# A change to a kernel

A Trainium2 kernel in raw Bass. Each change is traced through the code before it is run; then its result is given, and at the end why.

## The inputs

From the reference program:

~~~python
kernel_name = 'mk_seq_preln_d2_jaxref_r8_10a7f3'
~~~

The reference program's inputs, by name, type and shape:

~~~text
L0_attn_x: float32 [4, 512, 256]
L0_attn_Wq: float32 [256, 256]
L0_attn_Wk: float32 [256, 256]
L0_attn_Wv: float32 [256, 256]
L0_attn_Wo: float32 [256, 256]
L0_ffn_W_up: float32 [1024, 256]
L0_ffn_W_gate: float32 [1024, 256]
L0_ffn_W_down: float32 [256, 1024]
L1_attn_w_qkv: float32 [768, 256]
L1_attn_b_qkv: float32 [768]
L1_attn_w_out: float32 [256, 256]
L1_attn_b_out: float32 [256]
L1_ffn_gate_w: float32 [16, 256]
L1_ffn_gate_b: float32 [16]
L1_ffn_w1_shared: float32 [256, 176]
L1_ffn_w2_shared: float32 [176, 256]
L1_ffn_w3_shared: float32 [256, 176]
L1_ffn_w1_routed: float32 [16, 256, 176]
L1_ffn_w2_routed: float32 [16, 176, 256]
L1_ffn_w3_routed: float32 [16, 256, 176]
~~~

## The kernel

This version passes the check below. Parts that the changes do not touch are left out, as marked.

~~~python
from contextlib import ExitStack
import concourse.bass as bass
from concourse import mybir
ALU = mybir.AluOpType
ACT = mybir.ActivationFunctionType
F32 = mybir.dt.float32
F32R = mybir.dt.float32r
BF16 = mybir.dt.bfloat16
X = mybir.AxisListType.X
P = 128
D = 256
KH = D // P
B, T = 4, 512
TJ = T // P
NTOK = B * T
NH, HD = 16, 16
NP = NH // 2
HS = 64
Q_LO, K_LO, AUX = 16, 32, 48
FF = 1024
FM = FF // P
# ... lines 22 to 26 left out
GROUP = 16
NEG = -1.0e30
EPS = 1e-5
TEPS = 1e-8
# ... lines 31 to 38 stand in the diff
LAG = 2
T_BANK, PO_BANK = 6, 7
LOGIT_BANK = PO_BANK
TURN_AT = ((0, 0), (1, 1), (2, 1), (3, 1))
def attention_order():
    order = []
    for s in range(-1, NP + LAG + 1):
        done = s - LAG - 1
# ... lines 47 to 61 left out
        if 0 <= s - LAG < NP:
            order.append(("value", s - LAG, TJ - 1))
    return order
ORDER = attention_order()
UNITS = [x for x in ORDER if x[0] in ("score", "scoreT")]
# ... lines 67 to 72 stand in the diff
def unit_slot(unit):
    return UNITS.index(unit) % 3
def load_expert_step(sp, wstage, u, slot, w1, w3, w2, done):
    ats = [w1[:, bass.ts(u, PAIR)], w3[:, bass.ts(u, PAIR)], w2[bass.ts(u, PAIR), :]]
# ... lines 77 to 83 stand in the diff
        def sem(name):
            return ctx.enter_context(nc.semaphore(name))
        ps = ctx.enter_context(nc.psum_tensor("ps", [P, 8, 512], F32))
        wq0 = sb("wq0", [P, 2, KH, 3 * D], F32R)
        wo0s = sb("wo0s", [P, 2, KH, D], F32R)
# ... lines 89 to 91 left out
        tup = sb("tup", [P, KH, FF], F32R)
        tgate = sb("tgate", [P, KH, FF], F32R)
        tdown = sb("tdown", [P, FM, D], F32R)
# ... lines 95 to 98 left out
        thalf = sb("thalf", [P, 3])
        tnhalf = sb("tnhalf", [P, 3])
# ... lines 101 to 105 left out
        ident = sb("ident", [P, P])
# ... lines 107 to 109 left out
        epsc = sb("epsc", [P, TJ])
        halfc = sb("halfc", [P, TJ])
        xin = sb("xin", [P, TJ, D])
        xres = sb("xres", [P, TJ, D])
        xn = sb("xn", [P, TJ, D])
        xt = sb("xt", [P, 2, KH, T], F32R)
        xt0 = sb("xt0", [P, 2, KH, T], F32R)
# ... lines 117 to 125 left out
        mv = sb("mv", [P, 2, TJ, 2])
        vareps = sb("vareps", [P, 2, TJ])
        rstd = sb("rstd", [P, 2, TJ])
# ... lines 129 to 135 left out
        score = sb("score", [P, TJ, LOGIT_PAD])
# ... lines 137 to 146 left out
        qk1 = big[:, 0:4096].rearrange("p (l m t) -> p l m t", l=2, m=4)
        ptr = big[:, 4096:8192].rearrange("p (l m t) -> p l m t", l=2, m=TJ)
        q1 = qv[:, 0:2 * T].rearrange("p (a t) -> p a t", a=2)
        q2 = qv[:, 2 * T:4 * T].rearrange("p (a t) -> p a t", a=2)
        v1 = qv[:, :].rearrange("p (l j n) -> p l j n", l=2, j=TJ)
# ... lines 152 to 157 stand in the diff
        split = sem("split")
# ... lines 159 to 165 stand in the diff
        x_loaded = sem("x_loaded")
        stats_done = [sem("stats0_done"), sem("stats_done")]
        aggr_done = [sem("aggr0_done"), sem("aggr_done")]
        vareps_done = [sem("vareps0_done"), sem("vareps_done")]
        rstd_done = [sem("rstd0_done"), sem("rstd_done")]
        xn_ready = [sem("xn0_ready"), sem("xn_ready")]
        xt0_psum = sem("xt0_psum")
        xt0_hi = sem("xt0_hi")
        xt0_lo = sem("xt0_lo")
        xt_psum = sem("xt_psum")
        xt_hi = sem("xt_hi")
        xt_lo = sem("xt_lo")
# ... lines 178 to 183 left out
        turn_read = sem("turn_read")
# ... lines 185 to 193 left out
        attn_psum = sem("attn_psum")
        x1_ready = sem("x1_ready")
# ... lines 196 to 201 left out
        x2_ready = sem("x2_ready")
# ... lines 203 to 218 left out
        bias_added = sem("bias_added")
# ... lines 220 to 226 stand in the diff
        probs_ready = sem("probs_ready")
        probt_psum = sem("probt_psum")
        probt_ready = sem("probt_ready")
        N_CONSTS = 12
# ... lines 231 to 233 left out
        UP, DOWN = 5, 7
        def staged(n):
            rows, cols = loads[n].shape
            c = rows // P
            return stage[:, n % 2, 0:c * cols].rearrange("p (c n) -> p c n", c=c)
# ... lines 239 to 241 left out
        def _(sp):
# ... lines 243 to 265 left out
            with sp.Fori(0, B - 1) as b:
                batch(b, True)
            batch(B - 1, False)
            sp.wait_ge(xt_psum, (B - 1) * 2 * NXT + 2 * XT_CTX + 2)
            load_expert_step(sp, wstage, 0, 0, w1, w3, w2, first_loaded)
# ... lines 271 to 279 stand in the diff
            pool.memset(mask_k[:], 0.0).then_inc(const_zero, 1)
            pool.memset(epsc[:], EPS).then_inc(consts, 1)
            pool.memset(halfc[:], -0.5).then_inc(consts, 1)
            pool.wait_ge(const_zero, 4)
            for m in (ident, identb):
                pool.affine_select(out=m[:], in_=m[:], compare_op=ALU.not_equal, fill=1.0, base=0,
                                   pattern=[[-1, P]], channel_multiplier=1).then_inc(consts, 1)
            pool.affine_select(out=mask_q[:], in_=mask_q[:], compare_op=ALU.is_ge, fill=NEG, base=0,
# ... lines 288 to 293 stand in the diff
            pool.memset(ka[P // 2:P, :, :].bitcast(F32), 0.0).then_inc(consts, 1)
            pool.wait_ge(consts, 9)
            pool.memset(kb[0:P // 2, :, :].bitcast(F32), 0.0).then_inc(consts, 1)
# ... lines 297 to 307 stand in the diff
                    loaded(pool, n)
# ... lines 309 to 315 stand in the diff
                    pool.wait_ge(scale_step, 4 * k + 1)
                    pool.tensor_scalar(tscale[:, k:k + 1], abstot[:, k:k + 1], 1.0 / (FF * D), TEPS,
                                       ALU.mult, ALU.add).then_inc(scale_step, 1)
                    pool.wait_ge(scale_step, 4 * k + 2)
                    pool.tensor_scalar(thalf[:, k:k + 1], tscale[:, k:k + 1], 0.5, 0.0,
                                       ALU.mult, ALU.add).then_inc(scale_step, 1)
# ... lines 322 to 344 stand in the diff
                pool.memset(qkt[:, :, NH:2 * NH, AUX:AUX + 2].bitcast(F32), 1.0).then_inc(pads_ready, 1)
                pool.memset(qkt[:, :, NH:2 * NH, AUX + 2:HS].bitcast(F32), 0.0).then_inc(pads_ready, 1)
            def rest(b, more):
                rstd_of(b * 3 + 1, 1)
# ... lines 349 to 357 left out
                pool.tensor_tensor(xres[:], xres[:], bo[:].rearrange("p (a n) -> p a n", a=1).to_broadcast([P, TJ, D]),
                                   ALU.add).then_inc(bias_added, 1)
                if more:
                    pool.wait_ge(xt_psum, b * 2 * NXT + 2 * XT_CTX + 2)
                    pool.tensor_tensor(pfence[:], epsc[:, 0:1], epsc[:, 0:1], ALU.add)
# ... lines 363 to 369 stand in the diff
                rest(b, True)
            rest(B - 1, False)
        @block.vector
# ... lines 373 to 388 stand in the diff
                if bias is None:
                    dve.tensor_tensor(xt[:, 1, kh], bank, xt[:, 0, kh].bitcast(F32), ALU.subtract)\
                        .then_inc(xt_lo, 1)
# ... lines 392 to 402 stand in the diff
                dve.tensor_tensor(qkt[:, j, 0:NH, Q_LO:Q_LO + HD], bank[:, 0:NH],
                                  qkt[:, j, 0:NH, 0:HD].bitcast(F32), ALU.subtract).then_inc(qk_lo, 1)
                dve.tensor_tensor(qkt[:, j, NH:2 * NH, K_LO:K_LO + HD], bank[:, NH:2 * NH],
                                  qkt[:, j, NH:2 * NH, 0:HD].bitcast(F32), ALU.subtract).then_inc(qk_lo, 1)
            def attention(b, first):
                for event in ORDER:
                    kind, p, u = event
                    if kind == "turn_k":
                        dve.wait_ge(turned, b * len(TURNS) + TURNS.index(event) + 1)
# ... lines 412 to 417 stand in the diff
                        dve.wait_ge(scored, b * 32 + n + 1)
                        dve.tensor_reduce(negm[:, p % 2, u], ps[:, 2 * s:2 * s + 2, 0:P * (u + 1)], X, ALU.max,
                                          negate=True).then_inc(max_done, 1)
                        if u == TJ - 1:
                            dve.wait_ge(max_done, b * 32 + n + 1)
                            aux = qkt[:, :, 2 * p:2 * p + 2, AUX]
                            dve.tensor_copy(aux, negm[:, p % 2]).then_inc(m_part, 1)
# ... lines 425 to 430 stand in the diff
                        g = p
                        dve.wait_ge(turned, b * len(TURNS) + TURNS.index(event) + 1)
# ... lines 433 to 435 left out
                        dve.tensor_tensor(xn[:, :, 4 * HD * g:4 * HD * (g + 1)].rearrange("p j (h c) -> p j h c", h=4),
# ... lines 437 to 449 stand in the diff
                    dve.wait_ge(up_psum, b * 2 * FM + 2 * m + 2)
# ... lines 451 to 453 left out
                    dve.tensor_tensor(hid[:, r], ps[:, 2 * r + 1], gated[:, r], ALU.mult).then_inc(hid_done, 1)
                    if more and m == LN0_AGGR - 1:
                        dve.wait_ge(x_loaded, b * 16 + 32)
# ... lines 457 to 463 stand in the diff
                    dve.wait_ge(down_psum, b * TJ + j + 1)
                    if j == 0:
# ... lines 466 to 471 stand in the diff
                    dve.scalar_tensor_tensor(qk1[:, 1, m], ps[:, m], bqk[:, m:m + 1], qk1[:, 0, m].bitcast(F32),
                                             ALU.add, ALU.subtract).then_inc(qk1_lo, 1)
# ... lines 474 to 497 left out
                for kh in range(KH):
                    low_half(b, XT_CTX, kh, bv[:, kh:kh + 1])
                for j in range(TJ):
                    dve.wait_ge(out1_psum, b * TJ + j + 1)
# ... lines 502 to 507 stand in the diff
                if part == 0:
                    dve.wait_ge(elog_done, b + 1)
                    dve.tensor_scalar(prob[:], elog[:], 1.0, None, ALU.add).then_inc(route, 1)
                    dve.wait_ge(route, at + 1)
                    dve.reciprocal(elog[:], prob[:]).then_inc(route, 1)
                elif part == 1:
                    dve.wait_ge(route, at + 2)
                    dve.tensor_tensor(s, elog[:], gb[:].rearrange("p (a e) -> p a e", a=1).to_broadcast(
                        [P, TJ, NE]), ALU.add).then_inc(route, 1)
                elif part == 2:
                    dve.wait_ge(route, at + 3)
                    dve.memset(fence[:], 0.0)
                    for j in range(TJ):
                        dve.max(top8[:, j], score[:, j]).then_inc(route, 1)
                elif part == 3:
                    dve.wait_ge(route, at + 3 + TJ)
                    dve.tensor_reduce(topsum[:], top8[:, :, 0:TOP_K], X, ALU.add).then_inc(route, 1)
                    dve.tensor_copy(top4[:, :, 0:TOP_K], top8[:, :, 0:TOP_K]).then_inc(route, 1)
                elif part == 4:
                    dve.wait_ge(route, at + 5 + TJ)
                    dve.reciprocal(topinv[:], topsum[:]).then_inc(route, 1)
                    for j in range(TJ):
                        dve.match_replace(others[:, j], top4[:, j], score[:, j], -3.0e38).then_inc(route, 1)
                elif part == 5:
                    dve.wait_ge(route, at + 6 + 2 * TJ)
                    dve.tensor_tensor(prob[:], others[:, :, 0:NE], s, ALU.not_equal).then_inc(route, 1)
                    dve.wait_ge(route, at + 7 + 2 * TJ)
                    dve.tensor_tensor(prob[:], prob[:], s, ALU.mult).then_inc(route, 1)
                else:
# ... lines 537 to 585 stand in the diff
            rest(B - 1, False)
            for part in range(ROUTER_PARTS):
                router(B - 1, part)
        @block.scalar
        def _(act):
            def high_half(b, t, kh, bias=None):
                bank = ps[:, XT_BANK[t] + kh]
                act.wait_ge(xt_psum, b * 2 * NXT + 2 * t + kh + 1)
                if bias is None:
# ... lines 595 to 604 stand in the diff
                    bank = ps[:, 2 * (j % 2)].rearrange("p (h a c) -> p h a c", h=2 * NH, a=1)
                    act.activation(qkt[:, j, 0:NH, 0:AUX].rearrange("p h (a c) -> p h a c", c=HD)[:, :, 0:3:2],
                                   bank[:, 0:NH].to_broadcast([P, NH, 2, HD]), ACT.Copy).then_inc(qk_hi, 1)
# ... lines 608 to 618 left out
            def attention(b, first):
                for event in ORDER:
                    kind, p, u = event
                    if kind in ("turn_k", "turn_q", "turn_shifted_q"):
# ... lines 623 to 633 left out
                                act.wait_ge(scored_t, b * 32 + TJ * (p - 1))
# ... lines 635 to 640 stand in the diff
                        w = T - P * u
# ... lines 642 to 646 left out
                    elif kind == "copy_out":
                        act.wait_ge(pv_done, b * 32 + 8 * (p + 1))
# ... lines 649 to 663 stand in the diff
                def high(m):
                    act.wait_ge(hid_done, b * FM + m + 1)
                    act.activation(hs[:, 0, m], hid[:, m % 2], ACT.Copy).then_inc(h_hi, 1)
# ... lines 667 to 675 left out
            def second_attention(b):
# ... lines 677 to 687 left out
                for i in range(TJ):
                    act.activation(ptr[:, 0, i], ps[:, 4 + i], ACT.Copy).then_inc(pt1_hi, 1)
# ... lines 690 to 707 stand in the diff
                act.wait_ge(logits_psum, b + 1)
                act.activation(elog[:], ps[:, LOGIT_BANK, 0:TJ * NE].rearrange("p (j e) -> p j e", j=TJ), ACT.Exp,
# ... lines 710 to 719 stand in the diff
            rest(B - 1, False)
            act.wait_ge(kept, 32 * B - 16)
# ... lines 722 to 736 stand in the diff
            def product(out, left, right, start=True, stop=True):
                terms = [(l, r, kh) for kh in range(KH) for l, r in ((0, 0), (1, 0), (0, 1))]
                for n, (l, r, kh) in enumerate(terms):
                    mm = pe.matmul(out, left(l, kh), right(r, kh), start=start and n == 0,
                                   stop=stop and n == len(terms) - 1)
                return mm
# ... lines 743 to 749 stand in the diff
                for j in range(TJ):
# ... lines 751 to 757 left out
                    product(ps[:, 2 * r + 1, 0:D], tokens, lambda part, kh: wq0[:, part, kh, 2 * D:3 * D])\
                        .then_inc(qkv_psum, 1)
            def turn_probs(b):
                pe.wait_ge(probs_ready, b + 1)
# ... lines 762 to 767 stand in the diff
                for event in ORDER:
                    kind, p, u = event
                    if kind.startswith("turn"):
                        n = TURNS.index(event)
# ... lines 772 to 810 left out
                    elif kind == "value":
# ... lines 812 to 818 left out
                        for h in range(2):
                            at = 32 * (2 * (p % 2) + h)
# ... lines 821 to 839 stand in the diff
                        for part in range(2):
                            mm = pe.matmul(ps[:, 4 + j, 0:D], hs[:, part, m, P * j:P * (j + 1)], tdown[:, m],
                                           start=m == 0 and part == 0, stop=m == FM - 1 and part == 1)
# ... lines 843 to 857 left out
            def second_attention(b, more):
# ... lines 859 to 878 left out
                for hh in range(KH):
                    for i in range(TJ):
                        if hh == 0:
                            pe.wait_ge(pt1_lo, b * TJ + i + 1)
                        for l, r in ((0, 0), (1, 0), (0, 1)):
                            mm = pe.matmul(ps[:, hh], v1[:, l, i, P * hh:P * (hh + 1)], ptr[:, r, i],
                                           start=i == 0 and l == 0 and r == 0, stop=i == TJ - 1 and r == 1)
                    mm.then_inc(xt_psum, 1)
                halves_ready(b, XT_CTX)
# ... lines 888 to 921 stand in the diff
        def sem(name):
            return ctx.enter_context(nc.semaphore(name))
        ps = ctx.enter_context(nc.psum_tensor("eps", [P, 8, 512], F32))
        routing = sb("routing", [P, 2, 2, NTOK])
        x3 = sb("x3", [P, NTOK // P, D])
        acc = sb("acc", [P, KH, NTOK])
        ident = sb("eident", [P, P])
# ... lines 929 to 951 left out
        acc_zeroed = sem("acc_zeroed")
# ... lines 953 to 966 left out
        def _(sp):
            def load_routing(u, slot):
                for s in range(2):
                    at = (2 * u + s - 2) * (P // GROUP)
                    rows = routing_d[bass.ds(at, P // GROUP), :].rearrange("(g a) n -> g a n", a=1)
                    sp.dma_start(routing[:, slot, s], rows.to_broadcast([P // GROUP, GROUP, NTOK]))\
                        .then_inc(routing_loaded[slot], 16)
            def load(u, slot):
# ... lines 975 to 980 stand in the diff
                load(2 * k, 0)
                load(2 * k + 1, 1)
            for c in range(B):
                sp.wait_ge(summed, c + 1)
# ... lines 985 to 988 left out
        def _(pool):
# ... lines 990 to 999 left out
            def step(u, slot):
                for n in range(NU):
                    pool.wait_ge(y_hi, NU * u + n + 1)
                    pool.tensor_tensor(ys[:, n % 4, 1], y[:, n % 2], ys[:, n % 4, 0].bitcast(F32), ALU.subtract)\
# ... lines 1004 to 1010 stand in the diff
# ... lines 1011 to 1043 left out
        def _(dve):
# ... lines 1045 to 1051 left out
            def step(u, slot, routed_round):
                shared = isinstance(u, int) and u == 0
                for n in range(NU):
# ... lines 1055 to 1069 left out
                    if n % 2 and not (shared and n == 1):
                        c = n // 2 - 1
                        if c < 0:
# ... lines 1073 to 1078 stand in the diff
                step(2 * k + 1, 1, k + 1)
                step(2 * k + 2, 0, k + 1)
            step(NPAIRS - 1, 1, LOOPS + 1)
            accumulate(B * NPAIRS - 1, B - 1)
# ... lines 1083 to 1090 left out
        def _(pe):
# ... lines 1092 to 1130 left out
            for c in range(B):
# ... lines 1132 to 1136 left out
                for j in range(TJ):
                    for half in range(KH):
                        at = D * (j % 2) + P * half
                        first = T * c + P * j
                        mm = pe.transpose(ps[:, 4 * (c % 2) + j // 2, at:at + P], acc[:, half, first:first + P],
                                          ident[:])
                mm.then_inc(acc_turned, 1)
def program(nc, t, out):
# ... lines 1145 to 1161 stand in the diff
    from concourse.bass_utils import run_bass_kernel_spmd as run
# ... lines 1163 to 1195 left out
~~~

## The check

Each version is built for the chip and then run in the instruction-level simulator with its race detector on. The run must end, and the outputs must be finite and agree with the reference within bounds. A version can fail by a data race, a semaphore race, a deadlock, NaN or inf, wrong values, a read of memory that it has not written, or a refusal by the build. The simulator fills memory that was never written with NaN and refuses most reads of bytes that still belong to an earlier tile.

## Change 1, to the kernel above

~~~diff
--- before.py
+++ after.py
@@ -31,8 +31,10 @@
 LOGIT_PAD = 20
 XT_Z, XT_LN1, XT_LN2, XT_CTX, XT_LN3 = range(5)
 NXT = 5
-XT_BANK = {XT_Z: 0, XT_LN1: 0, XT_LN2: 0, XT_CTX: 0, XT_LN3: 4}
+XT_BANK = {XT_Z: 2, XT_LN1: 0, XT_LN2: 0, XT_CTX: 0, XT_LN3: 4}
 XT0_BANK = 2
+WO_BANK = (4, 5, 0, 1)
+HALF = T // 2
 ROUTER_PARTS = 7
 ROUTER_PAIR = 1
 LN0_AGGR = 4
@@ -67,6 +69,12 @@
 TURNS = [x for x in ORDER if x[0].startswith("turn")]
 TURN_READS = {"turn_k": 2, "turn_q": 1, "turn_shifted_q": 1, "turn_out": 1}
 N_TURN_READS = sum(TURN_READS[k] for k, _, _ in TURNS)
+TERNARY_AT = ((4, 0), (5, 3), (7, 3))
+ABS_AT = (("scoreT", 0, 0), ("scoreT", 1, 0), ("scoreT", 3, 0))
+NORM3_AT = ORDER[0]
+LOGITS_AT = ("score", 0, 1)
+Z_AT = ("value", NP - 1, TJ - 2)
+assert NORM3_AT[0] == "turn_k"
 def turn_reads(event):
     n = TURNS.index(event)
     return sum(TURN_READS[k] for k, _, _ in TURNS[: n + 1])
@@ -77,7 +85,7 @@
     for k in range(3):
         sp.dma_start(wstage[:, slot, k], ats[k].rearrange("(c p) n -> p c n", p=P)).then_inc(done, 16)
 def layers(nc, x, wqkv0, wo0, w_up, w_gate, w_down, wqkv1, bqk1, bv1, wo1, bo1, gate_w, gate_b,
-           w1, w3, w2, x3_d, routing_d, stage, below, absout, xt4, big, wstage):
+           w1, w3, w2, x3_d, routing_d, stage, below, absout, xt4, big, wstage, kept):
     with ExitStack() as ctx:
         def sb(name, shape, dt=F32):
             return ctx.enter_context(nc.sbuf_tensor(name, shape, dt))
@@ -152,6 +160,8 @@
         gated = pt[:, 0]
         hid = pt[:, 1]
         p1 = pt[:, 0:2].rearrange("p a h t -> p (a h) t")
+        def by_tokens(bank):
+            return ps[:, bank].rearrange("p (k t) -> p k t", k=KH)
         w_loaded = [sem("w_loaded_even"), sem("w_loaded_odd")]
         bias_loaded = sem("bias_loaded")
         qkv0_split = sem("qkv0_split")
@@ -159,7 +169,7 @@
         split_end = sem("split_end")
         abs_summed = sem("abs_summed")
         scale_step = sem("scale_step")
-        tern_step = sem("tern_step")
+        below_done = sem("below_done")
         ternary = sem("ternary")
         const_zero = sem("const_zero")
         consts = sem("consts")
@@ -220,7 +230,6 @@
         x3_ready = sem("x3_ready")
         x3_stored = sem("x3_stored")
         first_loaded = sem("first_loaded")
-        kept = sem("kept")
         logits_psum = sem("logits_psum")
         elog_done = sem("elog_done")
         route = sem("route")
@@ -271,9 +280,17 @@
             load_expert_step(sp, wstage, 1, 1, w1, w3, w2, first_loaded)
             sp.wait_ge(first_loaded, 96)
             sp.wait_ge(x3_stored, 16 * B)
-            sp.wait_ge(kept, 32 * B)
         @block.gpsimd
         def _(pool):
+            def rstd_of(count, k):
+                for g in range(2):
+                    tiles = slice(2 * g, 2 * g + 2)
+                    pool.wait_ge(aggr_done[k], TJ * count - 2 + 2 * g)
+                    pool.tensor_tensor(vareps[:, k, tiles], mv[:, k, tiles, 1], epsc[:, tiles], ALU.add)\
+                        .then_inc(vareps_done[k], 1)
+                    pool.wait_ge(vareps_done[k], 2 * count - 1 + g)
+                    pool.tensor_tensor(rstd[:, k, tiles], vareps[:, k, tiles], halfc[:, tiles], ALU.pow)\
+                        .then_inc(rstd_done[k], 1)
             pool.memset(ident[:], 0.0).then_inc(const_zero, 1)
             pool.memset(identb[:], 0.0).then_inc(const_zero, 1)
             pool.memset(mask_q[:], 0.0).then_inc(const_zero, 1)
@@ -288,6 +305,8 @@
                                pattern=[[-1, P]], channel_multiplier=1).then_inc(consts, 1)
             pool.affine_select(out=mask_k[:], in_=mask_k[:], compare_op=ALU.is_ge, fill=NEG, base=0,
                                pattern=[[1, P]], channel_multiplier=-1).then_inc(consts, 1)
+            pool.wait_ge(consts, 2)
+            rstd_of(1, 0)
             pool.memset(vh[:, :, :, HD:HD + 1], 1.0).then_inc(consts, 1)
             pool.memset(vh[:, :, :, HD + 1:32], 0.0).then_inc(consts, 1)
             pool.wait_ge(consts, 8)
@@ -297,11 +316,6 @@
             pool.wait_ge(consts, 10)
             pool.memset(score[:, :, NE:LOGIT_PAD], NEG).then_inc(consts, 1)
             pool.memset(top4[:, :, TOP_K:8], NEG).then_inc(consts, 1)
-            def rstd_of(count, k):
-                pool.wait_ge(aggr_done[k], TJ * count)
-                pool.tensor_tensor(vareps[:, k], mv[:, k, :, 1], epsc[:], ALU.add).then_inc(vareps_done[k], 1)
-                pool.wait_ge(vareps_done[k], count)
-                pool.tensor_tensor(rstd[:, k], vareps[:, k], halfc[:], ALU.pow).then_inc(rstd_done[k], 1)
             def prepare_weights():
                 parts = {1: wo0s, 2: wq1, 3: wo1s, 4: gws}
                 for n, w in parts.items():
@@ -309,7 +323,7 @@
                     pool.tensor_copy(w[:, 0], staged(n)).then_inc(split, 1)
                     pool.wait_ge(split, n)
                     pool.tensor_tensor(w[:, 1], staged(n), w[:, 0].bitcast(F32), ALU.subtract).then_inc(split_end, 1)
-                for k, w in enumerate((tup, tgate, tdown)):
+                for k in range(3):
                     pool.wait_ge(abs_summed, k + 1)
                     pool.partition_all_reduce(abstot[:, k:k + 1], abssum[:, k:k + 1], P,
                                               bass.bass_isa.ReduceOp.add).then_inc(scale_step, 1)
@@ -322,23 +336,10 @@
                     pool.tensor_scalar(tnhalf[:, k:k + 1], tscale[:, k:k + 1], -0.5, 0.0,
                                        ALU.mult, ALU.add).then_inc(scale_step, 1)
                     pool.wait_ge(scale_step, 4 * k + 4)
-                    flat = w[:, :, :].rearrange("p c n -> p (c n)")
-                    for h in range(2):
-                        part = slice(1024 * h, 1024 * h + 1024)
-                        src = stage[:, (UP + k) % 2, part]
-                        steps = 5 * k + 3 * h
-                        pool.tensor_scalar(below[:], src, tnhalf[:, k:k + 1], 1.0, ALU.is_lt, ALU.mult)\
-                            .then_inc(tern_step, 1)
-                        pool.wait_ge(tern_step, steps + 1)
-                        pool.tensor_scalar(src, src, thalf[:, k:k + 1], 1.0, ALU.is_gt, ALU.mult)\
-                            .then_inc(tern_step, 1)
-                        pool.wait_ge(tern_step, steps + 2)
-                        pool.tensor_tensor(flat[:, part], src, below[:], ALU.subtract)\
-                            .then_inc(tern_step if h == 0 else split_end, 1)
-                        if h == 0:
-                            pool.wait_ge(tern_step, steps + 3)
-                        else:
-                            pool.wait_ge(split_end, 5 + k)
+                    if k == 2:
+                        pool.wait_ge(split_end, 5)
+                    pool.tensor_scalar(below[:, k % 2], stage[:, (UP + k) % 2], tnhalf[:, k:k + 1], 1.0,
+                                       ALU.is_lt, ALU.mult).then_inc(below_done, 1)
                 pool.tensor_tensor(tsgd[:], tscale[:, 1:2], tscale[:, 2:3], ALU.mult).then_inc(ternary, 1)
             def pads():
                 pool.memset(qkt[:, :, 0:NH, AUX:HS].bitcast(F32), 0.0).then_inc(pads_ready, 1)
@@ -363,7 +364,6 @@
                     pads()
                 rstd_of(b * 3 + 3, 1)
             pads()
-            rstd_of(1, 0)
             prepare_weights()
             pool.wait_ge(bias_loaded, 64)
             with pool.Fori(0, B - 1) as b:
@@ -373,16 +373,22 @@
         def _(dve):
             def statistics(k, j, src):
                 dve.bn_stats(stats[:, k, j], src[:, j]).then_inc(stats_done[k], 1)
-            def aggregate(count, k):
-                dve.wait_ge(stats_done[k], TJ * count)
+            def aggregate(count, k, tiles):
+                dve.wait_ge(stats_done[k], TJ * count - TJ + tiles[-1] + 1)
                 dve.memset(fence[:], 0.0)
-                for j in range(TJ):
+                for j in tiles:
                     dve.bn_aggr(mv[:, k, j], stats[:, k, j]).then_inc(aggr_done[k], 1)
             def normalised(count, k, src):
-                dve.wait_ge(rstd_done[k], count)
-                for j in range(TJ):
+                for j in range(TJ):
+                    if j % 2 == 0:
+                        dve.wait_ge(rstd_done[k], 2 * count - 1 + j // 2)
                     dve.tensor_scalar(xn[:, j], src[:, j], mv[:, k, j, 0:1], rstd[:, k, j:j + 1],
                                       ALU.subtract, ALU.mult).then_inc(xn_ready[k], 1)
+            def tile_statistics(b, n, j, ready):
+                dve.wait_ge(ready, b * TJ + j + 1)
+                statistics(1, j, xres)
+                if j % 2:
+                    aggregate(b * 3 + n, 1, (j - 1, j))
             def low_half(b, t, kh, bias=None):
                 bank = ps[:, XT_BANK[t] + kh]
                 dve.wait_ge(xt_hi, b * 2 * NXT + 2 * t + kh + 1)
@@ -392,11 +398,17 @@
                 else:
                     dve.scalar_tensor_tensor(xt[:, 1, kh], bank, bias, xt[:, 0, kh].bitcast(F32),
                                              ALU.add, ALU.subtract).then_inc(xt_lo, 1)
+            def low_tokens(b, t, g):
+                at = slice(HALF * g, HALF * (g + 1))
+                dve.wait_ge(xt_hi, b * 2 * NXT + 2 * t + g + 1)
+                dve.tensor_tensor(xt[:, 1, :, at], by_tokens(XT_BANK[t] + g), xt[:, 0, :, at].bitcast(F32),
+                                  ALU.subtract).then_inc(xt_lo, 1)
             def low_halves0(b):
-                for kh in range(KH):
-                    dve.wait_ge(xt0_hi, b * 2 + kh + 1)
-                    dve.tensor_tensor(xt0[:, 1, kh], ps[:, XT0_BANK + kh], xt0[:, 0, kh].bitcast(F32), ALU.subtract)\
-                        .then_inc(xt0_lo, 1)
+                for g in range(2):
+                    at = slice(HALF * g, HALF * (g + 1))
+                    dve.wait_ge(xt0_hi, b * 2 + g + 1)
+                    dve.tensor_tensor(xt0[:, 1, :, at], by_tokens(XT0_BANK + g),
+                                      xt0[:, 0, :, at].bitcast(F32), ALU.subtract).then_inc(xt0_lo, 1)
             def low_heads(b, j):
                 dve.wait_ge(qk_hi, b * 8 + 2 * j + 2)
                 bank = ps[:, 2 * (j % 2)].rearrange("p (h c) -> p h c", h=2 * NH)
@@ -412,6 +424,8 @@
                         if p >= 4:
                             dve.wait_ge(scored_t, b * 32 + TJ * (p - 3))
                         dve.tensor_copy(kb[P // 2:P, p % 4], ps[P // 2:P, T_BANK]).then_inc(turn_read, 1)
+                        if event == NORM3_AT and not first:
+                            low_norm3(b - 1)
                     elif kind == "score":
                         n = TJ * p + u
                         s = unit_slot(event)
@@ -425,6 +439,13 @@
                             dve.wait_ge(m_part, b * NP + p + 1)
                             dve.tensor_tensor(qkt[:, :, 2 * p:2 * p + 2, AUX + 1], negm[:, p % 2],
                                               aux.bitcast(F32), ALU.subtract).then_inc(m_ready, 1)
+                        if first and (p, u) in TERNARY_AT:
+                            k = TERNARY_AT.index((p, u))
+                            w = (tup, tgate, tdown)[k]
+                            dve.wait_ge(below_done, k + 1)
+                            dve.scalar_tensor_tensor(w[:, :, :].rearrange("p c n -> p (c n)"), stage[:, (UP + k) % 2],
+                                                     thalf[:, k:k + 1], below[:, k % 2], ALU.is_gt, ALU.subtract)\
+                                .then_inc(split_end, 1)
                         if not first and p >= ROUTER_PAIR and TJ * (p - ROUTER_PAIR) + u < ROUTER_PARTS:
                             router(b - 1, TJ * (p - ROUTER_PAIR) + u)
                     elif kind == "turn_out":
@@ -437,13 +458,16 @@
                                           rows[:, :, :, 0:HD],
                                           zinv[:].rearrange("p j (h a) -> p j h a", a=1).to_broadcast([P, TJ, 4, HD]),
                                           ALU.mult).then_inc(turn_read, 1)
-                for kh in range(KH):
-                    low_half(b, XT_Z, kh)
+                    if event == Z_AT:
+                        low_half(b, XT_Z, 0)
+                low_half(b, XT_Z, 1)
                 if not first:
                     dve.wait_ge(x3_stored, b * 16)
                 for j in range(TJ):
                     dve.wait_ge(attn_psum, b * TJ + j + 1)
-                    dve.tensor_tensor(xres[:, j], ps[:, 2 + j, 0:D], xin[:, j], ALU.add).then_inc(x1_ready, 1)
+                    dve.tensor_tensor(xres[:, j], ps[:, WO_BANK[j], 0:D], xin[:, j], ALU.add).then_inc(x1_ready, 1)
+                    if j:
+                        tile_statistics(b, 1, j - 1, x1_ready)
             def feed_forward(b, more):
                 for m in range(FM):
                     r = m % 2
@@ -457,7 +481,7 @@
                         for j in range(TJ):
                             statistics(0, j, xin)
                     elif more and m == LN0_AGGR:
-                        aggregate(b + 2, 0)
+                        aggregate(b + 2, 0, (0, 1, 2, 3))
                     elif more and m == LN0_AGGR + 2:
                         normalised(b + 2, 0, xin)
                 for j in range(TJ):
@@ -466,6 +490,8 @@
                         dve.wait_ge(ternary, 1)
                     dve.scalar_tensor_tensor(xres[:, j], ps[:, 4 + j, 0:D], tsgd[:, 0:1], xres[:, j],
                                              ALU.mult, ALU.add).then_inc(x2_ready, 1)
+                    if j:
+                        tile_statistics(b, 2, j - 1, x2_ready)
             def second_attention(b):
                 for m in range(4):
                     dve.wait_ge(qk1_hi, b * 4 + m + 1)
@@ -502,6 +528,11 @@
                     if j == 0:
                         dve.wait_ge(bias_added, b + 1)
                     dve.tensor_tensor(xres[:, j], ps[:, 4 + j, 0:D], xres[:, j], ALU.add).then_inc(x3_ready, 1)
+                    if j:
+                        tile_statistics(b, 3, j - 1, x3_ready)
+            def low_norm3(b):
+                for g in range(2):
+                    low_tokens(b, XT_LN3, g)
             def router(b, part):
                 at = b * N_ROUTE
                 s = score[:, :, 0:NE]
@@ -537,49 +568,41 @@
                     dve.wait_ge(route, at + 8 + 2 * TJ)
                     dve.tensor_tensor(probs[:], prob[:], topinv[:].rearrange(
                         "p (j a) -> p j a", a=1).to_broadcast([P, TJ, NE]), ALU.mult).then_inc(probs_ready, 1)
-            dve.wait_ge(qkv0_split, 1)
-            dve.tensor_tensor(wq0[:, 1], staged(0), wq0[:, 0].bitcast(F32), ALU.subtract).then_inc(qkv0_split, 1)
-            dve.wait_ge(bias_loaded, 64)
             def rest(b, more):
-                for j in range(TJ):
-                    dve.wait_ge(x1_ready, b * TJ + j + 1)
-                    statistics(1, j, xres)
-                aggregate(b * 3 + 1, 1)
+                tile_statistics(b, 1, TJ - 1, x1_ready)
                 normalised(b * 3 + 1, 1, xres)
-                for kh in range(KH):
-                    low_half(b, XT_LN1, kh)
+                for g in range(2):
+                    low_tokens(b, XT_LN1, g)
                 feed_forward(b, more)
-                for j in range(TJ):
-                    dve.wait_ge(x2_ready, b * TJ + j + 1)
-                    statistics(1, j, xres)
-                aggregate(b * 3 + 2, 1)
+                tile_statistics(b, 2, TJ - 1, x2_ready)
                 if more:
                     low_halves0(b + 1)
                 normalised(b * 3 + 2, 1, xres)
-                for kh in range(KH):
-                    low_half(b, XT_LN2, kh)
+                for g in range(2):
+                    low_tokens(b, XT_LN2, g)
                 second_attention(b)
-                for j in range(TJ):
-                    dve.wait_ge(x3_ready, b * TJ + j + 1)
-                    statistics(1, j, xres)
-                aggregate(b * 3 + 3, 1)
+                tile_statistics(b, 3, TJ - 1, x3_ready)
                 if more:
                     low_heads(b + 1, 0)
                 normalised(b * 3 + 3, 1, xres)
                 if more:
                     for j in range(1, TJ):
                         low_heads(b + 1, j)
-                for kh in range(KH):
-                    low_half(b, XT_LN3, kh)
+                else:
+                    low_norm3(b)
             dve.wait_ge(x_loaded, 16)
             for j in range(TJ):
                 statistics(0, j, xin)
-            aggregate(1, 0)
+                if j % 2:
+                    aggregate(1, 0, (j - 1, j))
             normalised(1, 0, xin)
+            dve.wait_ge(qkv0_split, 1)
+            dve.tensor_tensor(wq0[:, 1], staged(0), wq0[:, 0].bitcast(F32), ALU.subtract).then_inc(qkv0_split, 1)
             low_halves0(0)
             for j in range(TJ):
                 low_heads(0, j)
             attention(0, True)
+            dve.wait_ge(bias_loaded, 64)
             with dve.Fori(0, B - 1) as b:
                 rest(b, True)
                 attention(b + 1, False)
@@ -595,10 +618,15 @@
                     act.activation(xt[:, 0, kh], bank, ACT.Copy).then_inc(xt_hi, 1)
                 else:
                     act.activation(xt[:, 0, kh], bank, ACT.Identity, bias=bias).then_inc(xt_hi, 1)
+            def high_tokens(b, t, g):
+                at = slice(HALF * g, HALF * (g + 1))
+                act.wait_ge(xt_psum, b * 2 * NXT + 2 * t + g + 1)
+                act.activation(xt[:, 0, :, at], by_tokens(XT_BANK[t] + g), ACT.Copy).then_inc(xt_hi, 1)
             def high_halves0(b):
-                for kh in range(KH):
-                    act.wait_ge(xt0_psum, b * 2 + kh + 1)
-                    act.activation(xt0[:, 0, kh], ps[:, XT0_BANK + kh], ACT.Copy).then_inc(xt0_hi, 1)
+                for g in range(2):
+                    at = slice(HALF * g, HALF * (g + 1))
+                    act.wait_ge(xt0_psum, b * 2 + g + 1)
+                    act.activation(xt0[:, 0, :, at], by_tokens(XT0_BANK + g), ACT.Copy).then_inc(xt0_hi, 1)
             def high_heads(b):
                 for j in range(TJ):
                     act.wait_ge(qkv_psum, b * TJ + j + 1)
@@ -635,6 +663,8 @@
                         act.wait_ge(turned, b * len(TURNS) + TURNS.index(event) + 1)
                         rows = P // 2 if kind == "turn_k" else P
                         act.activation(to, ps[0:rows, T_BANK], ACT.Copy).then_inc(turn_read, 1)
+                        if event == NORM3_AT and not first:
+                            high_norm3(b - 1)
                     elif kind == "scoreT":
                         n = TJ * p + u
                         s = unit_slot(event)
@@ -649,15 +679,18 @@
                         if p >= 2:
                             act.wait_ge(turned, b * len(TURNS) + TURNS.index(("turn_out", p - 2, 0)) + 1)
                         act.activation(ot[:, p % 2], ps[:, PO_BANK], ACT.Copy).then_inc(out_copied, 1)
-                    if first and event in (("scoreT", 1, 0), ("scoreT", 3, 0), ("scoreT", 5, 0)):
-                        k = p // 2
+                    if first and event in ABS_AT:
+                        k = ABS_AT.index(event)
                         loaded(act, UP + k)
                         act.activation(absout[:], stage[:, (UP + k) % 2, :], ACT.Abs,
                                        accum_out=abssum[:, k:k + 1]).then_inc(abs_summed, 1)
-                if not first:
-                    act.wait_ge(kept, b * 32 - 16)
-                for kh in range(KH):
-                    high_half(b, XT_Z, kh)
+                    if event == LOGITS_AT and not first:
+                        keep_norm3(b - 1)
+                    if event == Z_AT:
+                        if not first:
+                            act.wait_ge(kept, b * 32 - 16)
+                        high_half(b, XT_Z, 0)
+                high_half(b, XT_Z, 1)
                 if not first:
                     keep_routing(b - 1)
             def feed_forward(b):
@@ -690,18 +723,23 @@
                 for kh in range(KH):
                     high_half(b, XT_CTX, kh, bv[:, kh:kh + 1])
             def rest(b, more):
-                for kh in range(KH):
-                    high_half(b, XT_LN1, kh)
+                for g in range(2):
+                    high_tokens(b, XT_LN1, g)
                 feed_forward(b)
                 if more:
                     high_halves0(b + 1)
-                for kh in range(KH):
-                    high_half(b, XT_LN2, kh)
+                for g in range(2):
+                    high_tokens(b, XT_LN2, g)
                 second_attention(b)
                 if more:
                     high_heads(b + 1)
-                for kh in range(KH):
-                    high_half(b, XT_LN3, kh)
+                else:
+                    high_norm3(b)
+                    keep_norm3(b)
+            def high_norm3(b):
+                for g in range(2):
+                    high_tokens(b, XT_LN3, g)
+            def keep_norm3(b):
                 act.wait_ge(xt_lo, b * 2 * NXT + 2 * NXT)
                 act.dma_start(xt4[:, bass.ts(b, 2 * KH)].bitcast(F32), xt[:].rearrange("p l k t -> p (l k) t").bitcast(F32))\
                     .then_inc(kept, 16)
@@ -710,10 +748,10 @@
                                scale=-1.0).then_inc(elog_done, 1)
             loaded(act, 0)
             act.activation(wq0[:, 0], staged(0), ACT.Copy).then_inc(qkv0_split, 1)
-            act.wait_ge(bias_loaded, 64)
             high_halves0(0)
             high_heads(0)
             attention(0, True)
+            act.wait_ge(bias_loaded, 64)
             with act.Fori(0, B - 1) as b:
                 rest(b, True)
                 attention(b + 1, False)
@@ -722,15 +760,18 @@
             keep_routing(B - 1)
         @block.tensor
         def _(pe):
-            def turn_halves(bank, src, done, ready):
-                for kh in range(KH):
-                    for j in range(TJ):
-                        if kh == 0:
-                            ready(j)
-                        mm = pe.transpose(ps[:, bank + kh, P * j:P * (j + 1)], src[:, j, P * kh:P * (kh + 1)], ident[:])
-                    mm.then_inc(done, 1)
-            def turn_norm(b, t, n):
-                turn_halves(XT_BANK[t], xn, xt_psum, lambda j: pe.wait_ge(xn_ready[1], b * 12 + TJ * (n - 1) + j + 1))
+            def turn_half(bank, kh, src):
+                for j in range(TJ):
+                    mm = pe.transpose(ps[:, bank + kh, P * j:P * (j + 1)], src[:, j, P * kh:P * (kh + 1)], ident[:])
+                mm.then_inc(xt_psum, 1)
+            def turn_norm(bank, done, ready, count):
+                for j in range(TJ):
+                    pe.wait_ge(ready, count + j + 1)
+                    for kh in range(KH):
+                        mm = pe.transpose(by_tokens(bank + j // 2)[:, kh, P * (j % 2):P * (j % 2 + 1)],
+                                          xn[:, j, P * kh:P * (kh + 1)], ident[:])
+                    if j % 2:
+                        mm.then_inc(done, 1)
             def halves_ready(b, t):
                 for kh in range(KH):
                     pe.wait_ge(xt_lo, b * 2 * NXT + 2 * t + kh + 1)
@@ -743,7 +784,7 @@
             def x_tile(j):
                 return lambda part, kh: xt[:, part, kh, P * j:P * (j + 1)]
             def turn_norm0(b):
-                turn_halves(XT0_BANK, xn, xt0_psum, lambda j: pe.wait_ge(xn_ready[0], b * TJ + j + 1))
+                turn_norm(XT0_BANK, xt0_psum, xn_ready[0], b * TJ)
             def project(b):
                 for kh in range(KH):
                     pe.wait_ge(xt0_lo, b * 2 + kh + 1)
@@ -762,6 +803,8 @@
                 for j in range(TJ):
                     mm = pe.transpose(ps[0:NE, T_BANK, P * j:P * (j + 1)], probs[:, j], ident[:])
                 mm.then_inc(probt_psum, 1)
+            def turn_norm3(b):
+                turn_norm(XT_BANK[XT_LN3], xt_psum, xn_ready[1], b * 12 + 2 * TJ)
             def attention(b, first):
                 pe.wait_ge(qk_lo, b * 8 + 8)
                 pe.wait_ge(pads_ready, b * 3 + 3)
@@ -821,19 +864,31 @@
                             mm = pe.matmul(ps[at:at + 32, PO_BANK, P * u:T], vh[:, u, 2 * p + h],
                                            pt[:, n % 3, h, 0:w], start=u == 0, stop=u == TJ - 1)
                         mm.then_inc(pv_done, 1)
-                turn_halves(XT_BANK[XT_Z], xn, xt_psum,
-                            lambda j: pe.wait_ge(turn_read, b * N_TURN_READS + N_TURN_READS))
+                    if not first and event == NORM3_AT:
+                        turn_norm3(b - 1)
+                    if not first and event == LOGITS_AT:
+                        logits(b - 1)
+                    if event == Z_AT:
+                        pe.wait_ge(turn_read, b * N_TURN_READS + turn_reads(("turn_out", 1, 0)))
+                        turn_half(XT_BANK[XT_Z], 0, xn)
+                pe.wait_ge(turn_read, b * N_TURN_READS + N_TURN_READS)
+                turn_half(XT_BANK[XT_Z], 1, xn)
                 if not first:
                     turn_probs(b - 1)
-                halves_ready(b, XT_Z)
                 pe.wait_ge(split_end, 1)
-                for j in range(TJ):
-                    product(ps[:, 2 + j, 0:D], x_tile(j), lambda part, kh: wo0s[:, part, kh]).then_inc(attn_psum, 1)
+                for kh in range(KH):
+                    pe.wait_ge(xt_lo, b * 2 * NXT + 2 * XT_Z + kh + 1)
+                    for j in range(TJ):
+                        for l, r in ((0, 0), (1, 0), (0, 1)):
+                            mm = pe.matmul(ps[:, WO_BANK[j], 0:D], x_tile(j)(l, kh), wo0s[:, r, kh],
+                                           start=kh == 0 and l == 0 and r == 0, stop=kh == 1 and r == 1)
+                        if kh == 1:
+                            mm.then_inc(attn_psum, 1)
                 if not first:
                     pe.wait_ge(probt_ready, b)
             def feed_forward(b):
                 halves_ready(b, XT_LN1)
-                pe.wait_ge(ternary, 1)
+                pe.wait_ge(split_end, 7)
                 def down(m):
                     pe.wait_ge(h_lo, b * FM + m + 1)
                     for j in range(TJ):
@@ -888,34 +943,36 @@
                 pe.wait_ge(split_end, 3)
                 for j in range(TJ):
                     product(ps[:, 4 + j, 0:D], x_tile(j), lambda part, kh: wo1s[:, part, kh]).then_inc(out1_psum, 1)
-            def router(b):
+            def logits(b):
                 halves_ready(b, XT_LN3)
                 pe.wait_ge(split_end, 4)
                 for j in range(TJ):
                     mm = product(ps[:, LOGIT_BANK, NE * j:NE * (j + 1)], x_tile(j), lambda part, kh: gws[:, part, kh])
                 mm.then_inc(logits_psum, 1)
             def rest(b, more):
-                turn_norm(b, XT_LN1, 1)
+                turn_norm(XT_BANK[XT_LN1], xt_psum, xn_ready[1], b * 12 + 0)
                 feed_forward(b)
                 if more:
                     turn_norm0(b + 1)
-                turn_norm(b, XT_LN2, 2)
+                turn_norm(XT_BANK[XT_LN2], xt_psum, xn_ready[1], b * 12 + 4)
                 second_attention(b, more)
                 if more:
                     project(b + 1)
-                turn_norm(b, XT_LN3, 3)
-                router(b)
-            pe.wait_ge(consts, N_CONSTS)
+                else:
+                    turn_norm3(b)
+                    logits(b)
+            pe.wait_ge(consts, 4)
             turn_norm0(0)
             pe.wait_ge(qkv0_split, 2)
             project(0)
+            pe.wait_ge(consts, N_CONSTS)
             attention(0, True)
             with pe.Fori(0, B - 1) as b:
                 rest(b, True)
                 attention(b + 1, False)
             rest(B - 1, False)
             turn_probs(B - 1)
-def experts(nc, w1, w3, w2, x3_d, routing_d, xt4, wstage, out):
+def experts(nc, w1, w3, w2, x3_d, routing_d, xt4, wstage, kept, out):
     with ExitStack() as ctx:
         def sb(name, shape, dt=F32):
             return ctx.enter_context(nc.sbuf_tensor(name, shape, dt))
@@ -975,6 +1032,7 @@
                 sp.wait_ge(y_ready, NU * (u - 1))
                 load_expert_step(sp, wstage, u, slot, w1, w3, w2, w_loaded[slot])
                 load_routing(u, slot)
+            sp.wait_ge(kept, 32 * B)
             load_routing(1, 1)
             sp.dma_start(x3[:], x3_d.rearrange("(j p) n -> p j n", p=P)).then_inc(x3_loaded, 16)
             with sp.Fori(1, LOOPS + 1) as k:
@@ -1004,7 +1062,6 @@
                         .then_inc(y_lo, 1)
                     if n == 3 and not (isinstance(u, int) and u == NPAIRS - 1):
                         split_low(u + 1, 1 - slot)
-            pool.memset(acc[:], 0.0).then_inc(acc_zeroed, 1)
             split_low(0, 0)
             steps(pool, step)
         @block.scalar
@@ -1073,6 +1130,7 @@
                             accumulate(B * u - 1, B - 1)
                         else:
                             accumulate(B * u + c, c)
+            dve.memset(acc[:], 0.0).then_inc(acc_zeroed, 1)
             dve.wait_ge(acc_zeroed, 1)
             step(0, 0, None)
             with dve.Fori(0, LOOPS) as k:
@@ -1145,17 +1203,18 @@
     x3_d = nc.dram_tensor("x3_kept", [NTOK, D], F32).ap()
     routing_d = nc.dram_tensor("routing_kept", [HID // GROUP, NTOK], F32).ap()
     with ExitStack() as ctx:
-        with nc.sbuf_tensor("stage", [P, 2, 2048], F32) as stage, nc.sbuf_tensor("below", [P, 1024], F32) as below, \
+        with nc.sbuf_tensor("stage", [P, 2, 2048], F32) as stage, nc.sbuf_tensor("below", [P, 2, 2048], BF16) as below, \
                 nc.sbuf_tensor("absout", [P, 2048], BF16) as absout:
             pass
         xt4 = ctx.enter_context(nc.sbuf_tensor("xt4", [P, B * 2 * KH, T], F32R))
         with nc.sbuf_tensor("wstage", [P, 2, 3, 2, PAIR], F32) as wstage:
             pass
         big = ctx.enter_context(nc.sbuf_tensor("big", [P, 8192], F32R))
+        kept = ctx.enter_context(nc.semaphore("kept"))
         layers(nc, t["x"], t["wqkv0"], t["wo0"], t["w_up"], t["w_gate"], t["w_down"], t["wqkv1"], t["bqk1"], t["bv1"],
                t["wo1"], t["bo1"], t["gate_w"], t["gate_b"], t["w1"], t["w3"], t["w2"], x3_d, routing_d,
-               stage, below, absout, xt4, big, wstage)
-        experts(nc, t["w1"], t["w3"], t["w2"], x3_d, routing_d, xt4, wstage, out)
+               stage, below, absout, xt4, big, wstage, kept)
+        experts(nc, t["w1"], t["w3"], t["w2"], x3_d, routing_d, xt4, wstage, kept, out)
 def kernel(**inputs):
     import numpy as np
     import concourse.bacc as bacc
~~~

### Trace

1. Hunks in order.
- Constants: `XT_BANK[XT_Z]` 0→2, `WO_BANK = (4, 5, 0, 1)`, `HALF` = 256, event tables.
- `kept` is allocated in `program`; its final wait moves from `layers` SP to `experts` SP.
- `by_tokens(bank)` views a bank as [kh, 256 tokens]; `tern_step` becomes `below_done`.
- Pool: `rstd_of` in two groups, called early after `consts >= 2`; ternary work cut to one `is_lt` into `below[:, k % 2]` (bf16, [P,2,2048]).
- DVE: per-pair `aggregate`, `tile_statistics`, `low_tokens`, ternary op at `TERNARY_AT`, `low_norm3` at `NORM3_AT`, `low_half(XT_Z, 0)` at `Z_AT`.
- ACT: `high_tokens`, Abs at `ABS_AT`, `high_norm3`, `keep_norm3` at `LOGITS_AT`.
- PE: `turn_half`, `turn_norm`; `turn_norm3` and `logits` of batch b-1 move into `attention(b)`; output projection reordered into `WO_BANK`; `split_end >= 7` replaces `ternary >= 1`; `consts` wait split into 4 and 12.
- `experts`: `acc` memset moves from Pool to DVE.

2. Statistics counts. Count 1: aggregates (0,1) wait `stats_done >= 2`, (2,3) wait 4. Pool waits `aggr_done` 2, then 4; `vareps_done` 1, 2; `normalised` waits `rstd_done` 1, 2. For b=3, n=3: count 12, stats waits 46 and 48, rstd 23 and 24, with two increments per call. The counts line up.

3. `consts`. The printed increments before `rstd_of(1, 0)` number six: `epsc`, `halfc`, `ident`, `identb`, `mask_q`, `mask_k`. Can different increments meet `pool.wait_ge(consts, 2)` or `pe.wait_ge(consts, 4)`? All increments come from Pool, attached to completion, and the Trainium skill (GPSIMD Engine Reference) states that each core works through instructions in order and an instruction completes when all eight cores finish. So 2 covers `epsc`/`halfc` and 4 covers `ident`, the only constant `turn_norm0` reads. `rstd_of(1, 0)` needs only `x_loaded` on DVE, so no cycle forms.

4. `split_end` now has two producers: Pool 1..4, DVE 5..7. DVE k=0 waits `below_done >= 1`; that Pool op follows the four subtracts in Pool's queue, behind `scale_step` waits, so the DVE increment is the fifth. `pool.wait_ge(split_end, 5)` for k=2 covers the rewrite of `below[:, 0]`. `pe.wait_ge(split_end, 7)` covers `tup`, `tgate`, `tdown`; `tsgd` keeps `dve.wait_ge(ternary, 1)`. Value: (src > half) − (src < −half), 0/1 exact in bf16, shapes 2048 on all sides. The load of weight 7 into slot 1 must follow DVE k=0 at ("score",4,0); the SP waits are left out. ACT blocks at ("scoreT",3,0) on that load. With LAG 2 and three unit slots, whether ("score",4,0) precedes it in `ORDER` is left out; the blocked Abs comes after that unit's own activation.

5. Space. `below` grows from 4 KiB to 8 KiB inside a block closed with `pass`; the total cannot be formed from the printed lines.

6. `xt_psum` order per batch: Z0, Z1, LN1 ×2, LN2 ×2, CTX ×2, LN3 ×2. LN3 of b-1 is issued at `ORDER[0]` of `attention(b)`, before Z of b. For b=1: LN3 gives 9, 10; ACT waits 0+8+g+1 = 9, 10; Z gives 11, 12 and `high_half(1, XT_Z, kh)` waits 11, 12. `xt_hi` and `xt_lo` follow the same order.

7. Banks 4, 5 for `turn_norm3(b-1)`. Earlier readers: the x3 adds on `ps[:, 4 + j]`, which precede `normalised` on DVE, and PE waits `xn_ready[1]`. Later writer: the unit with slot 2. `LOGITS_AT` is ("score",0,1), unit index 1 if ("score",0,0) is unit 0; `logits` there waits `xt_lo >= 10(b-1)+10`, so unit 2 is issued after both readers of banks 4 and 5 finished. ACT reads bank 4+g, DVE reads it only after `xt_hi`; PE writes bank 5 while ACT reads bank 4. No shared bank.

8. `logits` into `PO_BANK` (7) inside attention. Earlier reader: ACT `copy_out` of batch b-1, long closed through `out_copied`; x3 add on bank 7 closed as in step 7. Later writer: the first "value" matmul, needing `pt` from an ACT "scoreT" activation. ACT runs `keep_norm3` with the `elog` Exp at ("score",0,1), ahead of that activation in ACT's queue, which the Trainium skill (PSUM — Partial Sum Buffer) calls strict FIFO. The chain holds provided ("score",0,1) precedes the first "scoreT". The new `if event == LOGITS_AT` sits at loop level, so it fires for "score" events on ACT.

9. `xn`. `turn_norm3(b-1)` reads `xn` on PE; DVE `turn_out` of batch b overwrites it. DVE has passed `low_norm3(b-1)`, whose `xt_hi` wait follows the transposes. That closes the write-after-read.

10. `Z_AT` = ("value",7,2). `turn_half(2, 0, xn)` reads columns 0:128, which are groups g=0,1; the wait on `turn_reads(("turn_out",1,0))` covers them. Does bank 2 still hold scores? UNITS has 64 entries; index 63 has slot 0, 62 slot 2, 61 slot 1 (banks 2, 3). ("value",7,2) needs the Exp of ("scoreT",7,2); if the tail is ("scoreT",7,1..3) at 61..63, ACT read slot 1 before unit 62, and PE's wait in "value" covers it. `WO_BANK` avoiding 2, 3 agrees with this. Bank 3 is written after all turn reads. Later turns use `T_BANK` 6. The tail of `ORDER` is left out.

11. `xt` overwrite. `high_half(b, XT_Z, 0)` writes `xt[:, 0, 0]` after `kept >= 32b − 16`. For b=1 that is 16: the `xt4` DMA of batch 0; `keep_routing(0)` is issued later. For b=2: 48 = xt4(0), routing(0), xt4(1), and routing(1) is not yet issued, so all three must be complete. PE's `logits` reads of `xt` end before `xt_psum` 11.

12. Output projection. Four groups in four distinct banks, `start` once per bank at kh=0, l=0, r=0. In kh=1 `stop` fires only on (0,1), the last term. Banks 4, 5, 0, 1 held units 62 and 63, consumed before their "value" matmuls. kh=0 matmuls read `xt[:, :, 0]` while ACT and DVE write `xt[:, :, 1]`: disjoint. `turn_norm(XT_LN1)` then writes bank 0 at j=0 after `xn_ready >= 12b+1`; the x1 add on bank 0 is j=2, earlier in DVE's queue than `normalised`.

13. `tile_statistics` timing. `stats[:, 1, j]` and `mv[:, 1]` are rewritten for n=2 after `normalised(n=1)` and the `xt_hi` waits of `low_tokens` that follow it, with Pool's read closed by `rstd_done`. For x3, Pool's `xres += bo` is awaited at j=0. In `rest`, `normalised` reads `mv` after `rstd_done`, which follows `aggr_done`.

14. Moved waits. `bias_loaded` now precedes `rest`; `gb`, `bqk`, `bv` are read only later. DVE's `wq0[:, 1]` op keeps its `qkv0_split` chain. In `experts`, `sp.wait_ge(kept, 128)` precedes `load_routing(1, 1)` and the `x3` load. `xt4` is read by PE in left-out lines; ACT's `act.wait_ge(kept, 32 * B - 16)` in `layers` already covers the last `xt4` DMA before the block ends. DVE waits on its own `acc` memset.

15. Weighing. No fault is certain from the printed lines. The possible ones, in order: a bank or `xt` race that depends on the unseen `ORDER`, a cycle through the load of weight 7, SBUF space. The riskiest new access is `turn_norm3` in banks 4, 5 during attention, closed by `halves_ready(b, XT_LN3)` in `logits`. The forecast is a pass.

Verdict before the run: it passes the check (chance of passing: 66 in 100).

### Result

The version passed the check.

## Why change 1 passed

A near version failed with a data race:

~~~text
PsumBankConflict: PSUM bank conflict (core 0): Activation READ(ps) and the earlier PE WRITE(ps) both use PSUM bank 2, partitions 0-31, and nothing orders them: the earlier instruction is PE instruction #5 and engine Activation is only synchronized with PE instructions through #4.
Prior Instruction I-2278 :  PE Matmult wait:S[xn0_ready]>=3 out=[dt.float32@ps_set+1280:[[4096, 128], [1, 128]]] in=[dt.float32@ident_set:[[128, 128], [1, 128]], dt.float32@xn_set+512:[[1024, 128], [1, 128]]] start_tensor_calc=True stop_tensor_calc=True is_transpose=True tile_size=(128, 128) tile_position=(0, 0) 
[cut]
~~~

From that version to this one (the hunks that bear on the fault; 4 others are left out):

~~~diff
--- before.py
+++ after.py
@@ -161,4 +161,6 @@
         hid = pt[:, 1]
         p1 = pt[:, 0:2].rearrange("p a h t -> p (a h) t")
+        def by_tokens(bank):
+            return ps[:, bank].rearrange("p (k t) -> p k t", k=KH)
         w_loaded = [sem("w_loaded_even"), sem("w_loaded_odd")]
         bias_loaded = sem("bias_loaded")
@@ -400,5 +402,5 @@
                 at = slice(HALF * g, HALF * (g + 1))
                 dve.wait_ge(xt_hi, b * 2 * NXT + 2 * t + g + 1)
-                dve.tensor_tensor(xt[:, 1, :, at], ps[:, XT_BANK[t]:XT_BANK[t] + KH, at], xt[:, 0, :, at].bitcast(F32),
+                dve.tensor_tensor(xt[:, 1, :, at], by_tokens(XT_BANK[t] + g), xt[:, 0, :, at].bitcast(F32),
                                   ALU.subtract).then_inc(xt_lo, 1)
             def low_halves0(b):
@@ -406,5 +408,5 @@
                     at = slice(HALF * g, HALF * (g + 1))
                     dve.wait_ge(xt0_hi, b * 2 + g + 1)
-                    dve.tensor_tensor(xt0[:, 1, :, at], ps[:, XT0_BANK:XT0_BANK + KH, at],
+                    dve.tensor_tensor(xt0[:, 1, :, at], by_tokens(XT0_BANK + g),
                                       xt0[:, 0, :, at].bitcast(F32), ALU.subtract).then_inc(xt0_lo, 1)
             def low_heads(b, j):
@@ -621,10 +622,10 @@
                 at = slice(HALF * g, HALF * (g + 1))
                 act.wait_ge(xt_psum, b * 2 * NXT + 2 * t + g + 1)
-                act.activation(xt[:, 0, :, at], ps[:, XT_BANK[t]:XT_BANK[t] + KH, at], ACT.Copy).then_inc(xt_hi, 1)
+                act.activation(xt[:, 0, :, at], by_tokens(XT_BANK[t] + g), ACT.Copy).then_inc(xt_hi, 1)
             def high_halves0(b):
                 for g in range(2):
                     at = slice(HALF * g, HALF * (g + 1))
                     act.wait_ge(xt0_psum, b * 2 + g + 1)
-                    act.activation(xt0[:, 0, :, at], ps[:, XT0_BANK:XT0_BANK + KH, at], ACT.Copy).then_inc(xt0_hi, 1)
+                    act.activation(xt0[:, 0, :, at], by_tokens(XT0_BANK + g), ACT.Copy).then_inc(xt0_hi, 1)
             def high_heads(b):
                 for j in range(TJ):
@@ -768,5 +769,6 @@
                     pe.wait_ge(ready, count + j + 1)
                     for kh in range(KH):
-                        mm = pe.transpose(ps[:, bank + kh, P * j:P * (j + 1)], xn[:, j, P * kh:P * (kh + 1)], ident[:])
+                        mm = pe.transpose(by_tokens(bank + j // 2)[:, kh, P * (j % 2):P * (j % 2 + 1)],
+                                          xn[:, j, P * kh:P * (kh + 1)], ident[:])
                     if j % 2:
                         mm.then_inc(done, 1)
~~~

The tightest place is the new `turn_norm`, which increments its semaphore after token tiles 1 and 3, so ACT copies the first 256 tokens while PE still transposes the last 256. The line that keeps it right is `by_tokens(bank + j // 2)`: tiles 0 and 1 fill one bank, tiles 2 and 3 the next, and `high_halves0`, `low_halves0`, `high_tokens` and `low_tokens` read only `by_tokens(... + g)`.

The near version wrote `ps[:, bank + kh, P * j:P * (j + 1)]` and read `ps[:, XT0_BANK:XT0_BANK + KH, at]`, so each half lay in banks 2 and 3. The message names I-2278, waiting `xn0_ready>=3` and writing `ps_set+1280` = 2·512 + 256: bank 2, tile j=2, kh=0, PE instruction #5. ACT, likely `high_halves0(0)` at g=0 after `xt0_psum >= 1`, was ordered only through #4. The columns were disjoint, but the Trainium skill (PSUM — Partial Sum Buffer) states that two engines on one bank and quadrant collide whatever the address, giving wrong reads; the message applies that rule. The original kernel had the same bank layout, protected by `mm.then_inc(done, 1)` only after all four tiles of a bank. The chip is not run.

The trace in hindsight. The forecast was right, and step 7 decided it: "PE writes bank 5 while ACT reads bank 4. No shared bank." That is the `by_tokens` argument, made only for `turn_norm3`; `turn_norm0` in banks 2 and 3, where the near version failed, was not traced for banks. Steps 4, 7, 8, 10 and 14 rested on left-out lines (`ORDER`, the SP waits, the PE reads of `xt4`), and step 5 formed no total. The pass settles, for the build and the simulator, the cycle through weight 7, the SBUF space and the races that depend on `ORDER`.

To carry over. When a change signals a reader after part of a set of PE writes to PSUM, check that the part released and the part still being written lie in different banks (or quadrants); disjoint columns of one bank are not enough.
